# A change to a kernel

A Trainium2 kernel in Tile. Each change is traced through the code before it is run; then its result is given, and at the end why.

## The inputs

From the reference program:

~~~python
kernel_name = 'mk_cond_resid_d2_seqx_r4_6b2098'
_drawn_inputs = setup_inputs
def setup_inputs(seed: int=0):
    np.random.seed(seed)
    _w = jnp.asarray
    def _rec_inputs():
        import jax
        import jax.numpy as jnp
        _rk = jax.random.key(seed)
        x = -0.0003929 + 0.9999 * jax.random.normal(jax.random.fold_in(_rk, 1), (128, 64, 256), jnp.float32)
        _lenS = 64 - jax.random.randint(jax.random.fold_in(_rk, 7), (128,), 0, max(1, 64 // 4) + 1, jnp.int32)
        _lenS2 = 64 - jax.random.randint(jax.random.fold_in(_rk, 8), (128,), 0, max(1, 64 // 4) + 1, jnp.int32)
        itok_B_0_2 = jax.random.randint(jax.random.fold_in(_rk, 11), (128,), 0, 3, jnp.int32)
        condB_zX = jax.random.uniform(jax.random.fold_in(_rk, 12), (128,), jnp.float32, 0.0, 0.983423)
        condB_zY = jax.random.uniform(jax.random.fold_in(_rk, 13), (128,), jnp.float32, 0.0, 0.979075)
        condB_zR = jax.random.uniform(jax.random.fold_in(_rk, 14), (128,), jnp.float32, 0.0, 0.9968)
        return (x, itok_B_0_2, condB_zX, condB_zY, condB_zR)
    x, itok_B_0_2, condB_zX, condB_zY, condB_zR = _rec_inputs()
    def _L0_cond_setup():
        import jax, jax.numpy as jnp
        import numpy as np
        B, S, D, F, E = (8, 512, 256, 1024, 5)
        def _dense(x, wi_, wo_):
            return jax.nn.relu(x @ wi_) @ wo_
        key = jax.random.key(seed)
        ks = jax.random.split(key, 9)
        sc = 0.02
        return {'hidden_states': jax.random.normal(ks[0], (B, S, D), jnp.float32), 'type_label': jax.random.randint(ks[1], (B,), 0, E, jnp.int32), 'wi': jax.random.normal(ks[2], (E, D, F), jnp.float32) * sc, 'wo': jax.random.normal(ks[3], (E, F, D), jnp.float32) * sc, 'swi': jax.random.normal(ks[4], (2, D, F), jnp.float32) * sc, 'swo': jax.random.normal(ks[5], (2, F, D), jnp.float32) * sc, 'g1': jax.random.normal(ks[6], (3 * D, D), jnp.float32) * sc, 'g2': jax.random.normal(ks[7], (D, 3), jnp.float32) * sc}
    _L0_cond_all = _L0_cond_setup()
    _L0_cond_in = {k: v for k, v in _L0_cond_all.items() if k in ('wi', 'wo', 'swi', 'swo', 'g1', 'g2')}
    del _L0_cond_all
    def _L1_cond_setup():
        import jax, jax.numpy as jnp
        import numpy as np
        key = jax.random.key(seed)
        k1, k2, k3, k4 = jax.random.split(key, 4)
        B, H, W = (64, 256, 256)
        return {'y': jax.random.uniform(k1, (B, H, W), dtype=jnp.float32), 'zX': jax.random.uniform(k2, (B, 1), dtype=jnp.float32), 'zY': jax.random.uniform(k3, (B, 1), dtype=jnp.float32), 'zR': jax.random.uniform(k4, (B, 1), dtype=jnp.float32), 'dx': 1, 'dy': 1}
    _L1_cond_all = _L1_cond_setup()
    _L1_cond_in = {k: v for k, v in _L1_cond_all.items() if k in ()}
    del _L1_cond_all
    return {'x': x, 'itok_B_0_2': itok_B_0_2, 'condB_zX': condB_zX, 'condB_zY': condB_zY, 'condB_zR': condB_zR, 'L0_cond_wi': _L0_cond_in['wi'], 'L0_cond_wo': _L0_cond_in['wo'], 'L0_cond_swi': _L0_cond_in['swi'], 'L0_cond_swo': _L0_cond_in['swo'], 'L0_cond_g1': _L0_cond_in['g1'], 'L0_cond_g2': _L0_cond_in['g2']}
def setup_inputs(seed=0):
    import zlib
    import numpy as np
    out = dict(_drawn_inputs(seed))
    spreads = {}
    factors = {'L0_cond_g1': 8.0, 'L0_cond_g2': 8.0}
    for name, (base, spread) in spreads.items():
        noise = np.random.default_rng([zlib.crc32(name.encode()), seed]).standard_normal(out[name].shape)
        drawn = base * np.exp(spread * noise) if base else spread * noise
        out[name] = jnp.asarray(drawn.astype(out[name].dtype))
    for name, factor in factors.items():
        out[name] = (out[name] * factor).astype(out[name].dtype)
    return out
~~~

## The kernel

This version passes the check below. Parts that the changes do not touch are left out, as marked.

~~~python
from contextlib import ExitStack
import concourse.bass as bass
import concourse.tile as tile
from concourse import mybir
from concourse._compat import with_exitstack
from concourse.masks import make_identity
F32 = mybir.dt.float32
F32R = mybir.dt.float32r
I32 = mybir.dt.int32
AF = mybir.ActivationFunctionType
ALU = mybir.AluOpType
AX = mybir.AxisListType
SP = mybir.EngineType.SP
P = 128
B, S, D, F = 128, 64, 256, 1024
NE = 5
NF = F // P
NQ = NF // 2
NB = 4
NU = B // NB + NE * (NB - 1) // NB
NSLOT = NU * NB
NBIG = (B // NB - NE + 2) // 2
NSURE = B // NB + 1 - 2 * NBIG
GROUPS = [(2 * NB * g, 2 * NB) for g in range(NBIG)] + [(u * NB, NB) for u in range(2 * NBIG, NU)]
NG = len(GROUPS)
NRUN = NBIG + NSURE
ST = 4
NT = S // ST
NP = NT // 2
N = ST * B
# ... lines 31 to 33 left out
B11, B21, B22, T1, T2, T3, T4 = range(7)
@with_exitstack
def cond_resid_kernel(ctx: ExitStack, tc: tile.TileContext, xg, xs, xn, itok, z, we, ws, g1, g2, out):
    nc = tc.nc
    const = ctx.enter_context(tc.tile_pool(name="const", bufs=1))
    wpool = ctx.enter_context(tc.tile_pool(name="wpool", bufs=1))
    win = ctx.enter_context(tc.tile_pool(name="win", bufs=2))
    pool4 = ctx.enter_context(tc.tile_pool(name="pool4", bufs=25))
    small = ctx.enter_context(tc.tile_pool(name="small", bufs=16))
    opool = ctx.enter_context(tc.tile_pool(name="opool", bufs=4))
    ppool = ctx.enter_context(tc.tile_pool(name="ppool", bufs=6, space=bass.MemoryType.PSUM))
    pseed = ctx.enter_context(tc.tile_pool(name="pseed", bufs=2, space=bass.MemoryType.PSUM))
    dram = ctx.enter_context(tc.tile_pool(name="dram", bufs=1, space=bass.MemoryType.DRAM))
    eo_d = dram.tile([NSLOT * NT, ST * D], F32, name="eo_d")
    wi_d = [dram.tile([P, 2, 7, P], F32, name=f"wi_d{i}") for i in range(2 * NQ)]
    def psum(name):
        return ppool.tile([P, 512], F32, tag="ps", name=name)
    def seeded(name):
        return pseed.tile([P, 512], F32, tag="pb", name=name)
    def slot4(name, dtype=F32R):
        return pool4.tile([P, 2, 512], dtype, tag="t4", name=name)
    def slot2(name, dtype=F32):
        return small.tile([P, 512], dtype, tag="s2", name=name)
    def mm(out_ap, lhsT, rhs, start, stop):
        tc.keep_in_program_order(
            nc.tensor.matmul(out_ap, lhsT=lhsT, rhs=rhs, start=start, stop=stop, skip_group_check=True)
        )
    class Ordered:
        on = False
# ... lines 63 to 70 left out
    vec, act, gps = (Ordered(engine) for engine in (nc.vector, nc.scalar, nc.gpsimd))
    def in_order(on):
        Ordered.on = on
    def dma(dst, src):
        tc.keep_in_program_order(nc.sync.dma_start(dst, src))
    def split(dst_hi, dst_lo, src, lo_eng):
        act.activation(dst_hi, src, AF.Copy)
        lo_eng.tensor_tensor(dst_lo, src, dst_hi.bitcast(F32), ALU.subtract)
    wsr, wop, wip = {}, {}, {}
    def load_ws(u, c0=0, c1=512):
        if u not in wsr:
            wsr[u] = slot4(f"wsr{u}", F32)
        e, q = divmod(u, NQ)
        dma(wsr[u][:, :, c0:c1], ws[e, :, 2 * q : 2 * q + 2, c0:c1])
    def split_wo(u):
        wop[u] = wpool.tile([P, 2, 2, D], F32R, name=f"wo{u}")
        split(wop[u][:, :, 0, :], wop[u][:, :, 1, :], wsr[u][:, :, 256:512], vec)
    wsum = {}
    def sum_wi(u, eng):
        r = wsr[u]
        s = wsum[u] = slot2(f"wsum{u}")
        s1, s2, s3, s4 = (s[:, i * P : (i + 1) * P] for i in range(4))
        a11, a12, a21, a22 = (r[:, i, j * P : (j + 1) * P] for i in range(2) for j in range(2))
        eng.tensor_tensor(s1, a21, a22, ALU.add)
        eng.tensor_tensor(s2, s1, a11, ALU.subtract)
        eng.tensor_tensor(s3, a11, a21, ALU.subtract)
        eng.tensor_tensor(s4, a12, s2, ALU.subtract)
    def split_wi(u):
        r = wsr[u]
        w = win.tile([P, 2, 7, P], F32R, tag="w", name=f"wi{u}")
        a22, s = r[:, 1, P : 2 * P], wsum.pop(u)
        for b0, b1, src in ((A11, A22, r[:, 0, 0:256]), (A22, S1, a22), (S1, S4 + 1, s)):
            dst = w[:, :, b0:b1, :].rearrange("p h b c -> p h (b c)")
            split(dst[:, 0, :], dst[:, 1, :], src, vec)
        wip[u] = w
    def keep_wi(u):
        dma(wi_d[u], wip[u].bitcast(F32))
    def load_wi(n, q):
        u = (n % 2) * NQ + q
        w = win.tile([P, 2, 7, P], F32R, tag="w", name=f"wi{n}_{q}")
        dma(w.bitcast(F32), wi_d[u])
        wip[n * NQ + q] = w
    xraw, xop, xsum = {}, {}, {}
    def load_x(p, order=((0, 0), (1, 0), (0, 1), (1, 1))):
        for k, l in order:
            xraw[p, k, l] = slot2(f"xr{p}_{k}{l}")
            dma(xraw[p, k, l], xs[2 * p + l, :, k, :])
    def sum_x(p, i, eng):
        b11, b12, b21, b22 = (xraw[p, k, l] for k in range(2) for l in range(2))
        if i == T1:
            xsum[p, T1] = slot2(f"xt{p}_1")
            eng.tensor_tensor(xsum[p, T1], b12, b11, ALU.subtract)
        elif i == T2:
            xsum[p, T2] = slot2(f"xt{p}_2")
            eng.tensor_tensor(xsum[p, T2], b22, xsum[p, T1], ALU.subtract)
        elif i == T3:
            xsum[p, T3] = slot2(f"xt{p}_3")
            eng.tensor_tensor(xsum[p, T3], b22, b12, ALU.subtract)
        else:
            xsum[p, T4] = slot2(f"xt{p}_4")
            eng.tensor_tensor(xsum[p, T4], b21, xsum[p, T2], ALU.subtract)
    def split_x(p, i, eng):
        src = {B11: (0, 0), B21: (1, 0), B22: (1, 1)}
        src = xraw[(p,) + src[i]] if i in src else xsum[p, i]
        x = xop[p, i] = slot4(f"x{p}_{i}")
        split(x[:, 0, :], x[:, 1, :], src, eng)
    load_x(0, ((0, 0),))
    load_ws(0, 0, 256)
    load_x(0, ((1, 0),))
# ... lines 140 to 145 stand in the diff
    for i in range(2):
        pw = seeded(f"pm_idle{i}")
        for _ in range(NWARM // 2):
            mm(pw, idle[:, :P], idle, True, True)
    it_i = const.tile([P, 1], I32, name="it_i")
    nc.gpsimd.dma_start(it_i, itok)
    zt = const.tile([P, 3], F32, name="zt")
    g1t = opool.tile([P, ST + 2, D], F32, tag="yb", name="g1t")
    g2t = const.tile([P, 2, 3], F32, name="g2t")
    ident = const.tile([P, P], F32, name="ident")
    tab = const.tile([1, NSLOT + NU + 1], I32, name="tab")
    gidx = const.tile([P, NT], I32, name="gidx")
    gone = const.tile([P, 1], I32, name="gone")
    def order_batches():
        make_identity(nc, ident)
        tri = const.tile([P, P], F32, name="tri")
        gps.memset(tri, 1.0)
        gps.affine_select(
            out=tri, in_=tri, compare_op=ALU.is_gt, fill=0.0, base=0, pattern=[[1, P]], channel_multiplier=-1
        )
        ones = const.tile([P, P], F32, name="ones")
        gps.memset(ones, 1.0)
        io_i = const.tile([P, NSLOT], I32, name="io_i")
        gps.iota(io_i, pattern=[[1, NSLOT]], base=0, channel_multiplier=0)
# ... lines 170 to 172 left out
        gps.iota(bc_i, pattern=[[0, 1]], base=0, channel_multiplier=1)
# ... lines 174 to 181 left out
        pm = psum("pm_cnt")
        mm(pm[:, 0:NE], tri, oh, True, True)
        mm(pm[:, NE : 2 * NE], ones, oh, True, True)
# ... lines 185 to 187 left out
        vec.tensor_scalar(cnt, pm[:, NE : 2 * NE], float(NB - 1), None, ALU.add)
# ... lines 189 to 210 left out
        slot = const.tile([P, 1], F32, name="slot")
        vec.tensor_reduce(slot, rank, AX.X, ALU.add)
        gf = const.tile([P, NT], F32, name="gf")
        slot16 = const.tile([P, 1], F32, name="slot16")
        vec.tensor_scalar(slot16, slot, float(NT), None, ALU.mult)
        vec.tensor_scalar(gf, io[:, :NT], slot16, None, ALU.add)
        vec.tensor_copy(gidx, gf)
        vec.tensor_scalar(gone, gf[:, 0:1], float(ST), None, ALU.mult)
# ... lines 219 to 221 left out
        pm3 = psum("pm_perm")
        mm(pm3[0:1, 0:NSLOT], bc, own, True, True)
        vec.memset(tab, 0)
        vec.tensor_copy(tab[:, 0:NSLOT], pm3[0:1, 0:NSLOT])
        first = io[0:1, :].rearrange("p (g j) -> p g j", j=NB)[:, :, 0:1].rearrange("p g j -> p (g j)")
        ge = [const.tile([1, NU], F32, name=f"ge{i}") for i in range(2)]
        gt = const.tile([1, NU], F32, name="gt")
        vec.tensor_scalar(ge[0], first, base[0:1, 1:2], None, ALU.is_ge)
        vec.tensor_scalar(ge[1], first, base[0:1, NE : NE + 1], float(NE - 1), ALU.is_lt, ALU.mult)
        for e in range(2, NE):
            vec.tensor_scalar(gt, first, base[0:1, e : e + 1], None, ALU.is_ge)
            vec.tensor_add(ge[0], ge[0], gt)
        for e in range(NE + 1, 2 * NE):
            vec.tensor_scalar(gt, first, base[0:1, e : e + 1], None, ALU.is_ge)
# ... lines 236 to 238 left out
    def clear_spare():
        zero = pool4.tile([P, ST * D], F32, tag="t4", name="zero")
        vec.memset(zero, 0.0)
        r0, r1 = GROUPS[NRUN][0] * NT, NSLOT * NT
        for r in range(r0, r1, P):
            n = min(P, r1 - r)
            dma(eo_d[r : r + n, :], zero[:n, :])
# ... lines 246 to 249 left out
    def load_group_x(g):
        skip = "the table's entries are bounded on the chip"
        s0, n = GROUPS[g]
        xr = group_tile(g, [P, n, 2 * S], F32, f"gxr{g}")
        gval[g] = nc.values_load(
            tab[0:1, NSLOT + s0 // NB : NSLOT + s0 // NB + 1], engines=(SP,), min_val=0, max_val=NE - 1,
            skip_runtime_bounds_check_because=skip,
        )
        for j0 in range(0, n, NB):
            _, vals = nc.values_load_multi_w_load_instructions(
                tab[0:1, s0 + j0 : s0 + j0 + NB], engines=(SP,), min_val=0, max_val=B - 1,
                skip_runtime_bounds_check_because=skip,
            )
            for j in range(NB):
                dma(xr[:, j0 + j, :], xg[bass.ds(vals[j], 1), :, :].rearrange("o p k -> p (o k)"))
        gxr[g] = xr
    def load_group_w(g):
        for h in range(NQ):
            r = slot4(f"gwr{g}_{h}", F32)
            dma(r, we[bass.ds(gval[g], 1), :, 2 * h : 2 * h + 2, :].rearrange("o p f c -> p (o f) c"))
# ... lines 270 to 273 left out
    def load_first_group():
        load_group_x(0)
        for f in range(NF):
            graw[0, f] = slot2(f"gwr0_{f}")
            dma(graw[0, f], we[bass.ds(gval[0], 1), :, f, :].rearrange("o p c -> p (o c)"))
    def split_group_x(g):
        hi = group_tile(g, [P, 2, GROUPS[g][1], S], F32R, f"gxh{g}")
        lo = group_tile(g, [P, 2, GROUPS[g][1], S], F32R, f"gxl{g}")
        src = gxr.pop(g).rearrange("p j (k s) -> p k j s", k=2)
        act.activation(hi, src, AF.Copy)
        gps.tensor_tensor(lo, src, hi.bitcast(F32), ALU.subtract)
        gx[g] = (hi.rearrange("p k j s -> p k (j s)"), lo.rearrange("p k j s -> p k (j s)"))
    def split_group_w(g, f):
        w = slot4(f"gw{g}_{f}")
        split(w[:, 0, :], w[:, 1, :], graw[g, f], vec)
        gw[g, f] = w
    eot, yb, sh = {}, {}, {}
    wgt = const.tile([P, 3], F32, name="wgt")
    cz = const.tile([P, 3], F32, name="cz")
    gate_in = {}
    def gather(dst, src, idx):
        nc.gpsimd.indirect_dma_start(
            out=dst, out_offset=None, in_=src, in_offset=bass.IndirectOffsetOnAxis(ap=idx, axis=0)
        )
    def load_eo(t):
        eot[t] = pool4.tile([P, ST * D], F32, tag="t4", name=f"eo{t}")
        gather(eot[t], eo_d[:, :], gidx[:, t : t + 1])
    def load_y(t):
        yb[t] = opool.tile([P, ST + 2, D], F32, tag="yb", name=f"yb{t}")
        dma(yb[t][:, 2:, :], xn[:, t * ST : (t + 1) * ST, :])
    def load_gate():
        eog = small.tile([P, D], F32, tag="s2", name="eog")
        gather(eog, eo_d.rearrange("r (s d) -> (r s) d", d=D)[:, :], gone)
        gate_in["eo"] = eog
    def gate_shared():
        g = gate_in["s"] = small.tile([P, 4, P], F32, tag="s2", name="gis")
        pt = psum("pt_s")
        for i in range(4):
            tc.keep_in_program_order(
                nc.tensor.transpose(
                    pt[:, i * P : (i + 1) * P], sh[0, i // 2][:, 0, (i % 2) * P : (i % 2 + 1) * P], ident
# ... lines 315 to 317 left out
    def gate_expert():
        g = gate_in["e"] = small.tile([P, 2, P], F32, tag="s2", name="gie")
        pt = psum("pt_e")
# ... lines 321 to 325 left out
    def gate_hidden():
        gh = gate_in["h"] = small.tile([P, 2, P], F32, tag="s2", name="gh")
        ph = psum("pgh")
        src = [gate_in["e"][:, i, :] for i in range(2)] + [gate_in["s"][:, i, :] for i in range(4)]
        for m in range(2):
            for i in range(6):
                mm(ph[:, m * P : (m + 1) * P], g1t[:, i, m * P : (m + 1) * P], src[i], i == 0, i == 5)
        vec.tensor_scalar(gh.rearrange("p m c -> p (m c)"), ph[:, 0 : 2 * P], 0.0, None, ALU.max)
    def gate_weights():
        pl = psum("pl")
        for m in range(2):
            mm(pl[:, 0:3], gate_in["h"][:, m, :], g2t[:, m, :], m == 0, m == 1)
# ... lines 338 to 341 left out
        vec.tensor_scalar(nmx, nmx, -1.0, None, ALU.mult)
        act.activation(lg, lg, AF.Exp, bias=nmx)
        sm = const.tile([P, 1], F32, name="sm")
        vec.tensor_reduce(sm, lg, AX.X, ALU.add)
        vec.reciprocal(sm, sm)
        vec.tensor_scalar(wgt, lg, sm, None, ALU.mult)
    def step_factors():
        vec.tensor_add(cz[:, 0:1], zt[:, 0:1], zt[:, 1:2])
        vec.tensor_scalar(cz[:, 0:1], cz[:, 0:1], -2.0, 1.0, ALU.mult, ALU.add)
        vec.tensor_add(cz[:, 0:1], cz[:, 0:1], zt[:, 2:3])
        vec.tensor_scalar(cz[:, 1:2], zt[:, 2:3], -1.0, None, ALU.mult)
        vec.tensor_scalar(cz[:, 2:3], zt[:, 1:2], 2.0, None, ALU.mult)
    def add_y(t, src, j, rows):
        y = yb[t][:, 2 + rows[0] : 2 + rows[-1] + 1, :]
        vec.scalar_tensor_tensor(y, src, wgt[:, j : j + 1], y, ALU.mult, ALU.add)
    def start_y(t, half):
        e = eot[t].rearrange("p (s d) -> p s d", d=D)
        add_y(t, e[:, 2 * half : 2 * half + 2, :], 0, (2 * half, 2 * half + 1))
    def halo(t):
        if t == 0:
            act.activation(yb[0][:, 1:2, :], yb[0][:, 3:4, :], AF.Copy)
        else:
            act.activation(yb[t][:, 0:2, :], yb[t - 1][:, ST : ST + 2, :], AF.Copy)
    dif = {}
    def half_rows(t, half):
# ... lines 367 to 392 stand in the diff
    def begin_row(r):
        c = yb[NT - 1][:, r, :]
        a, q, zy[r] = (end_tile(f"end_{n}{r}") for n in "aqz")
# ... lines 396 to 403 stand in the diff
        vec.scalar_tensor_tensor(q, a, zt[:, 0:1], q, ALU.mult, ALU.add)
        if r == ST:
            part[r + 1] = end_tile("end_p")
            act.activation(part[r + 1], c, AF.Copy, scale=cz[:, 2:3])
        part[r] = q
        if r <= ST:
            gps.tensor_add(q, q, zy[r - 1])
    def end_row(r, queue):
        if r <= ST:
            gps.tensor_add(part[r], part[r], zy[r + 1])
        queue.dma_start(out[:, ST * (NT - 1) + r - 2, :], part[r])
    ha, hb, accs, late = {}, {}, {}, []
    def product(dst, w, i, x, start, stop):
        for j, (wp, xp) in enumerate(((0, 0), (0, 1), (1, 0))):
            mm(dst, w[:, wp, i, :], x[:, xp, :], start and j == 0, stop and j == 2)
    def hidden(store, key, src):
        h = slot4(f"h{key[0]}_{key[1]}{'ab'[store is hb]}")
        act.activation(h[:, 0, :], src, AF.Relu)
        vec.scalar_tensor_tensor(h[:, 1, :], src, 0.0, h[:, 0, :].bitcast(F32), ALU.max, ALU.subtract)
        store[key] = h
    def run(work):
        for w in work:
            w()
    def finish_late():
        run(late)
        late.clear()
    def unit(n, q, gaps, hooks):
        p, e = divmod(n, 2)
        w = wip.pop(n * NQ + q)
        f = 2 * q
        pa = psum(f"pa{n}_{q}")
        pb = seeded(f"pb{n}_{q}")
        product(pa, w, A11, xop[p, B11], True, False)
        act.activation(pb, pa, AF.Copy)
        finish_late()
        run(gaps[0])
        run(hooks[0])
        product(pb, w, S2, xop[p, T2], False, False)
        product(pa, w, A12, xop[p, B21], False, True)
        u2 = slot2(f"u2_{n}_{q}")
        act.activation(u2, pb, AF.Copy)
        hidden(ha, (n, f), pa)
        run(gaps[1])
        run(hooks[1])
        product(pb, w, S3, xop[p, T3], False, False)
        pd = psum(f"pd{n}_{q}")
        product(pd, w, S1, xop[p, T1], True, False)
        u3 = slot2(f"u3_{n}_{q}")
        act.activation(u3, pb, AF.Copy)
        c22 = slot2(f"c22_{n}_{q}")
        vec.tensor_tensor(c22, pd, u3, ALU.add)
        run(gaps[2])
        run(hooks[2])
        product(pb, w, A22, xop[p, T4], False, True)
        product(pd, w, S4, xop[p, B22], False, True)
        hidden(hb, (n, f + 1), c22)
        hidden(ha, (n, f + 1), pb)
# ... lines 461 to 496 stand in the diff
        def one(f):
            key = n, l, i
            if key not in accs:
                accs[key] = ppool.tile([P, 2, D], F32, tag="ps", name=f"acc{n}_{l}{i}")
            h, wo = store[n, f], wop[e * NQ + f // 2][:, f % 2, :, :]
            cols = slice(i * P, (i + 1) * P)
            if wide and n == 2 * NP - 1:
                for j in range(2):
                    mm(accs[key][:, 0, :], h[:, 0, cols], wo[:, j, :], f == 0 and j == 0, False)
            elif wide:
                mm(accs[key], h[:, 0, cols], wo, f == 0, False)
            else:
                mm(accs[key][:, 0, :], h[:, 1, cols], wo[:, 0, :], False, f == NF - 1)
                if f == NF - 1:
                    evacuate(n, l, i)
# ... lines 512 to 517 stand in the diff
    def evacuate(n, l, i):
        p, e = divmod(n, 2)
        t = 2 * p + l
        acc = accs.pop((n, l, i))
        if p == 0:
            if (t, e) not in sh:
                sh[t, e] = pool4.tile([P, ST, D], F32, tag="t4", name=f"sh{t}_{e}")
            o = sh[t, e][:, i, :]
            act.activation(o, acc[:, 0, :], AF.Copy)
            vec.tensor_add(o, acc[:, 1, :], o)
        else:
            for half in (0,) if n == 2 * NP - 1 else (1, 0):
                add_y(t, acc[:, half, :], 1 + e, (i, i))
    def shared_item(n, before, bg):
# ... lines 532 to 574 stand in the diff
        begin_row(ST + 1)
        end_row(ST + 1, nc.sync)
        end_row(ST, nc.scalar)
    hbuf, gacc, total = {}, {}, []
    def up(g, f):
        w, (xh, xl), cols = gw[g, f], gx[g], GROUPS[g][1] * S
        ps = (seeded if f % 2 and cols == 512 else psum)(f"up{g}_{f}")
        todo = [(k, wp, xx) for k in range(2) for wp, xx in ((0, xh), (0, xl), (1, xh))]
        for i, (k, wp, xx) in enumerate(todo):
            mm(ps[:, :cols], w[:, wp, k * P : (k + 1) * P], xx[:, k, :], i == 0, i == len(todo) - 1)
        hi = slot2(f"gh{g}_{f}", F32R)
        lo = slot2(f"gl{g}_{f}", F32R) if cols == 512 else hi[:, 256:512]
        act.activation(hi[:, :cols], ps[:, :cols], AF.Relu)
        vec.scalar_tensor_tensor(
            lo[:, :cols], ps[:, :cols], 0.0, hi[:, :cols].bitcast(F32), ALU.max, ALU.subtract
        )
        hbuf[g, f] = hi, lo
    def down(g, fs):
        w = [gw.pop((g, f)) for f in fs]
        m = GROUPS[g][1] * S // P
        h = [hbuf.pop((g, f)) for f in fs]
        if fs[0] == 0:
            gacc[g] = [ppool.tile([P, 2, D], F32, tag="ps", name=f"gacc{g}_{i}") for i in range(m)]
        for i in range(m):
            for j, f in enumerate(fs):
                mm(gacc[g][i], h[j][0][:, i * P : (i + 1) * P], w[j][:, :, 256:512], f == 0, False)
        for i in range(m):
            for j, f in enumerate(fs):
                mm(gacc[g][i][:, 0, :], h[j][1][:, i * P : (i + 1) * P], w[j][:, 0, 256:512], False, f == NF - 1)
            if fs[-1] == NF - 1:
                store_group(g, i)
        if fs[-1] == NF - 1:
            del gacc[g]
    def store_group(g, i):
        acc = gacc[g][i]
        o = small.tile([P, D], F32, tag="s2", name=f"ge{g}_{i}")
        if g < NRUN - 1:
            act.activation(o, acc[:, 0, :], AF.Copy)
            vec.tensor_add(o, acc[:, 1, :], o)
        else:
            both = small.tile([P, 2, D], F32, tag="s2", name=f"gb{g}_{i}")
            act.activation(both, acc, AF.Copy)
            gps.tensor_add(o, both[:, 0, :], both[:, 1, :])
        r0 = GROUPS[g][0] * S + i * P
        rows = eo_d.rearrange("r (s d) -> (r s) d", d=D)[r0 : r0 + P, :]
        dma(rows, o)
    def ahead(g, f):
        if g >= NRUN:
            return
        if f == 0:
            if g == NRUN - 3:
                slots = nc.values_load(
                    tab[0:1, NSLOT + NU : NSLOT + NU + 1], min_val=0, max_val=NSLOT,
                    skip_runtime_bounds_check_because="the table's entries are bounded on the chip",
                )
                total.append(slots)
            if g + 1 < NRUN:
# ... lines 632 to 637 stand in the diff
            if f == 4:
                split_group_x(g + 1)
            split_group_w(g + 1, f)
        elif f < 7:
            if f < 4:
                sum_x(1, T1 + f, gps)
            split_x(1, (B11, B21, T2, T3, T1, T4, B22)[f], vec)
    def stream(g0, g1):
        steps = [(g, tuple(range(f, f + LAG))) for g in range(g0, g1) for f in range(0, NF, LAG)]
        for i in range(len(steps) + 1):
            if i < len(steps):
                for f in steps[i][1]:
                    ahead(steps[i][0], f)
                    up(steps[i][0], f)
            if i >= 1:
                down(*steps[i - 1])
# ... lines 654 to 683 stand in the diff
        (3, 0): [load_first_group],
        (NQ, 0): [lambda: split_group_x(0)] + [lambda f=f: split_group_w(0, f) for f in range(FIRST)],
# ... lines 686 to 694 stand in the diff
            split_group_x(g)
            for f in range(NF):
                split_group_w(g, f)
            stream(g, g + 1)
    def ahead_w(n):
        return {
            (q, 3): [lambda m=n + (q + 2) // NQ, r=(q + 2) % NQ: load_wi(m, r)]
            for q in range(NQ)
            if n * NQ + q + 2 < 2 * NP * NQ
        }
    def join(*parts):
        bg = {}
        for part in parts:
# ... lines 708 to 793 stand in the diff
    import numpy as np
    from concourse.bass_utils import run_bass_kernel_spmd
    x = np.asarray(x)
    def weights(wi, wo):
        wi, wo = np.asarray(wi), np.asarray(wo)
        e = wi.shape[0]
        a = wi.reshape(e, 2, P, NF, P).transpose(0, 2, 3, 1, 4).reshape(e, P, NF, 2 * P)
        b = wo.reshape(e, NF, P, D).transpose(0, 2, 1, 3)
        return np.ascontiguousarray(np.concatenate([a, b], axis=-1))
    arrays = {
        "xg": np.ascontiguousarray(x.reshape(B, S, 2, P).transpose(0, 3, 2, 1)).reshape(B, P, 2 * S),
        "xs": np.ascontiguousarray(x.reshape(B, NT, ST, 2, P).transpose(1, 4, 3, 2, 0)).reshape(NT, P, 2, ST * B),
        "xn": np.ascontiguousarray(x),
        "itok": np.ascontiguousarray(np.asarray(itok_B_0_2).reshape(B, 1)),
        "z": np.ascontiguousarray(np.stack([np.asarray(v) for v in (condB_zX, condB_zY, condB_zR)], axis=1)),
        "we": weights(L0_cond_wi, L0_cond_wo),
        "ws": weights(L0_cond_swi, L0_cond_swo),
        "g1": np.ascontiguousarray(np.asarray(L0_cond_g1).reshape(6, P, D).transpose(1, 0, 2)),
        "g2": np.ascontiguousarray(np.asarray(L0_cond_g2).reshape(2, P, 3).transpose(1, 0, 2)),
    }
    nc = bacc.Bacc("TRN2", target_bir_lowering=False, num_devices=1)
    args = [
        nc.dram_tensor(f"{n}_in", a.shape, mybir.dt.from_np(a.dtype), kind="ExternalInput").ap()
        for n, a in arrays.items()
    ]
    args.append(nc.dram_tensor("y_out", (B, S, D), F32, kind="ExternalOutput").ap())
# ... lines 820 to 823 left out
~~~

## The check

Each version is built for the chip and then run in the instruction-level simulator with its race detector on. The run must end, and the outputs must be finite and agree with the reference within bounds. A version can fail by a data race, a semaphore race, a deadlock, NaN or inf, wrong values, a read of memory that it has not written, or a refusal by the build. The simulator fills memory that was never written with NaN and refuses most reads of bytes that still belong to an earlier tile. Tile gives a tile its slot at its first write; tiles of one tag take their slots in the order in which the code first writes them, while other ready work may be reordered; a deadlock over slots is found when the kernel is built. The race detector takes semaphore waits and drains, with what follows from them, as order. Queue order serves between TensorE's matmuls and transposes, except in the row-tile case below; on another engine it does not order a compute instruction's write after an earlier compute instruction's read, whatever the distance. It also counts as data races, when nothing orders them, two engines on one PSUM bank and 32-partition quadrant, reads included; two matmuls from different row tiles of one tiling mode into one bank and quadrant; and two Pool instructions in which different Q7 cores both read or both write the same 16 partitions, the cores being counted from each operand's start partition. A wait on an engine's compute instruction covers its earlier compute instructions. Most reads of SBUF or PSUM bytes last written under another tensor's name are refused, padding included.

## Change 1, to the kernel above

~~~diff
--- before.py
+++ after.py
@@ -140,6 +140,7 @@
     load_x(0, ((0, 1), (1, 1)))
     load_ws(0, 256, 512)
     load_ws(1)
+    load_ws(2)
     in_order(True)
     idle = small.tile([P, 512], mybir.dt.bfloat16, tag="s2", name="idle")
     vec.memset(idle, 0.0)
@@ -367,26 +368,42 @@
         if t == 0:
             return (2, 2) if half == 0 else (4, 1)
         return (1 + 2 * half, 2)
-    def diffuse_a(t, half):
+    def edges(dst, c, eng):
+        if eng is act:
+            act.activation(dst[..., 0 : D : D - 1], c[..., 1 : D - 1 : D - 3], AF.Copy, scale=2.0)
+        else:
+            eng.tensor_scalar(dst[..., 0 : D : D - 1], c[..., 1 : D - 1 : D - 3], 2.0, None, ALU.mult)
+    def diffuse_a(t, half, edge=None):
         y = yb[t]
         r0, n = half_rows(t, half)
         c = y[:, r0 : r0 + n, :]
         a, b, q = (small.tile([P, 2, D], F32, tag="s2", name=f"l{k}{t}_{r0}") for k in "abq")
-        dif[t, half] = a, b, q
+        dif[t, half] = a[:, :n, :], b[:, :n, :], q[:, :n, :], c
         gps.tensor_tensor(a[:, :n, 1 : D - 1], c[:, :, 0 : D - 2], c[:, :, 2:D], ALU.add)
-        gps.tensor_scalar(a[:, :n, 0 : D : D - 1], c[:, :, 1 : D - 1 : D - 3], 2.0, None, ALU.mult)
-        gps.tensor_tensor(
-            b[:, :n, :], y[:, r0 - 1 : r0 - 1 + n, :], y[:, r0 + 1 : r0 + 1 + n, :], ALU.add
-        )
+        edges(a[:, :n, :], c, edge or gps)
+        gps.tensor_tensor(b[:, :n, :], y[:, r0 - 1 : r0 - 1 + n, :], y[:, r0 + 1 : r0 + 1 + n, :], ALU.add)
         act.activation(q[:, :n, :], c, AF.Identity, bias=cz[:, 0:1], scale=cz[:, 1:2])
-    def diffuse_b(t, half):
+    def diffuse_b(t, half, step):
+        a, b, q, c = dif[t, half]
+        if step == 0:
+            vec.tensor_mul(q, q, c)
+        elif step == 1:
+            vec.scalar_tensor_tensor(q, a, zt[:, 0:1], q, ALU.mult, ALU.add)
+        else:
+            vec.scalar_tensor_tensor(q, b, zt[:, 1:2], q, ALU.mult, ALU.add)
+            diffuse_end(t, half)
+    def diffuse_end(t, half):
+        a, b, q, c = dif.pop((t, half))
         r0, n = half_rows(t, half)
-        a, b, q = dif.pop((t, half))
-        vec.tensor_mul(q[:, :n, :], q[:, :n, :], yb[t][:, r0 : r0 + n, :])
-        vec.scalar_tensor_tensor(q[:, :n, :], a[:, :n, :], zt[:, 0:1], q[:, :n, :], ALU.mult, ALU.add)
-        vec.scalar_tensor_tensor(q[:, :n, :], b[:, :n, :], zt[:, 1:2], q[:, :n, :], ALU.mult, ALU.add)
         s0 = ST * t + r0 - 2
-        dma(out[:, s0 : s0 + n, :], q[:, :n, :])
+        dma(out[:, s0 : s0 + n, :], q)
+    def diffuse_b_shared(t, half):
+        a, b, q, c = dif[t, half]
+        vec.tensor_mul(q, q, c)
+        for v, j in ((a, 0), (b, 1)):
+            act.activation(v, v, AF.Copy, scale=zt[:, j : j + 1])
+            gps.tensor_add(q, q, v)
+        diffuse_end(t, half)
     part, zy = {}, {}
     def end_tile(name):
         return small.tile([P, D], F32, tag="s2", name=name)
@@ -396,8 +413,8 @@
         last = r == ST + 1
         act.activation(q, c, AF.Identity, bias=cz[:, 0:1], scale=cz[:, 1:2])
         act.activation(zy[r], c, AF.Copy, scale=zt[:, 1:2])
-        (vec if last else gps).tensor_tensor(a[:, 1 : D - 1], c[:, 0 : D - 2], c[:, 2:D], ALU.add)
-        gps.tensor_scalar(a[:, 0 : D : D - 1], c[:, 1 : D - 1 : D - 3], 2.0, None, ALU.mult)
+        vec.tensor_tensor(a[:, 1 : D - 1], c[:, 0 : D - 2], c[:, 2:D], ALU.add)
+        edges(a, c, act)
         vec.tensor_mul(q, q, c)
         if last:
             vec.tensor_add(q, q, part[r])
@@ -461,36 +478,44 @@
         vec.tensor_tensor(pd, pd, u2, ALU.add)
         late.append(lambda: hidden(hb, (n, f), pd))
         run(hooks[3])
-    def plain_unit():
-        r = wsr[0]
-        w = slot4("wi_plain").rearrange("p h c -> p (h c)").rearrange("p (h f k c) -> p h f k c", h=2, f=2, k=2)
+    def plain_units():
         x12 = slot4("x12")
-        dst = [w[:, h, :, :, :].rearrange("p f k c -> p f (k c)") for h in range(2)]
+        w = []
+        def weights(u):
+            w.append(slot4(f"wi_plain{u}").rearrange("p h c -> p (h c)").rearrange("p (h f c) -> p h f c", h=2, f=2))
+            split(w[u][:, 0, :, :], w[u][:, 1, :, :], wsr[u][:, :, 0:256], vec)
+        def tile(u, l):
+            x = (xop[0, B11], xop[0, B21]) if l == 0 else (x12, xop[0, B22])
+            ps = [psum(f"pu{u}{l}{f}") for f in range(2)]
+            for k in range(2):
+                for j, (wp, xp) in enumerate(((0, 0), (0, 1), (1, 0))):
+                    for f in range(2):
+                        mm(
+                            ps[f], w[u][:, wp, f, k * P : (k + 1) * P], x[k][:, xp, :], k + j == 0, k == 1 and j == 2
+                        )
+            return [lambda f=f: hidden((ha, hb)[l], (0, 2 * u + f), ps[f]) for f in range(2)]
         split_x(0, B11, vec)
-        split(dst[0], dst[1], r[:, :, 0:256], vec)
+        weights(0)
         split_x(0, B21, vec)
         split(x12[:, 0, :], x12[:, 1, :], xraw[0, 0, 1], vec)
         split_x(0, B22, vec)
+        weights(1)
+        run(tile(0, 0))
+        split_wo(0)
+        run(tile(0, 1))
         for i in (T1, T2, T3, T4):
-            sum_x(0, i, gps)
-        split_wo(0)
-        sum_wi(1, vec)
-        x = {(0, 0): xop[0, B11], (1, 0): xop[0, B21], (0, 1): x12, (1, 1): xop[0, B22]}
-        for l in range(2):
-            ps = [psum(f"pu{l}{f}") for f in range(2)]
-            for k in range(2):
-                for j, (wp, xp) in enumerate(((0, 0), (0, 1), (1, 0))):
-                    for f in range(2):
-                        mm(ps[f], w[:, wp, f, k, :], x[k, l][:, xp, :], k + j == 0, k == 1 and j == 2)
-            for f in range(2):
-                if l == 0:
-                    hidden(ha, (0, f), ps[f])
-                else:
-                    late.append(lambda f=f, ps=ps: hidden(hb, (0, f), ps[f]))
-            if l == 0:
-                split_wi(1)
-                keep_wi(1)
-                split_x(0, T2, vec)
+            sum_x(0, i, vec)
+        wide, narrow = tile_a(0, 0)
+        run(tile(1, 0))
+        run(wide)
+        split_wo(1)
+        sum_wi(2, vec)
+        split_wi(2)
+        keep_wi(2)
+        split_x(0, T2, vec)
+        split_x(0, T3, vec)
+        late.extend(tile(1, 1))
+        run(narrow)
     def row_work(n, l, i, fs, wide):
         p, e = divmod(n, 2)
         store = (ha, hb)[l]
@@ -512,6 +537,8 @@
         return [lambda f=f: one(f) for f in fs]
     def tile_a(n, q):
         fs = (2 * q, 2 * q + 1)
+        if n == 2 * NP - 1:
+            return [[w for f in fs for i in range(ST) for w in row_work(n, 0, i, (f,), wide)] for wide in (True, False)]
         return [[w for i in range(ST) for w in row_work(n, 0, i, fs, wide)] for wide in (True, False)]
     def tile_b(n, rows, fs=range(NF)):
         return [[w for i in rows for w in row_work(n, 1, i, fs, wide)] for wide in (True, False)]
@@ -532,43 +559,52 @@
         last, first = n == 2 * NP - 1, n == 0
         for q in range(NQ):
             hooks = [bg.get((q, j), []) for j in range(4)]
-            if q == 0:
+            if first and q < 2:
+                gaps = None
+            elif q == 0:
                 wide, narrow = before
                 gaps = [wide[: len(wide) // 2], wide[len(wide) // 2 :], narrow]
             else:
                 wide, narrow = tile_a(n, q - 1)
                 gaps = [wide[:5], wide[5:], narrow]
             if first and q == 0:
-                plain_unit()
-            else:
+                plain_units()
+            elif not first or q > 1:
                 unit(n, q, gaps, hooks)
         wide, narrow = tile_a(n, NQ - 1)
+        if last:
+            finish_late()
+            run(wide)
+            run(narrow)
+            end_rows(n)
+            return None
         run(row_work(n, 1, 0, range(NF - 2), True))
         finish_late()
         run(wide)
         run(narrow)
         run(bg.get((NQ, 0), []))
         rest = row_work(n, 1, 0, (NF - 2, NF - 1), True)
-        if last:
-            end_rows(n, rest)
-            return None
         w1, _ = tile_b(n, (1,))
         run(rest + w1 + tile_b(n, (0, 1))[1])
         run(bg.get((NQ, 1), []))
         return tile_b(n, (2, 3))
-    def end_rows(n, rest):
+    def end_rows(n):
         t = NT - 1
-        halo(t)
+        zy[0] = end_tile("end_z0")
         for half in range(2):
-            diffuse_a(t - 1, half)
-        zy[0] = end_tile("end_z0")
+            diffuse_a(t - 1, half, act)
+            if half == 0:
+                halo(t)
         act.activation(zy[0], yb[t][:, 0, :], AF.Copy, scale=zt[:, 1:2])
+        diffuse_b(t - 1, 0, 0)
+        diffuse_b(t - 1, 0, 1)
         for i in range(ST):
             wide, narrow = tile_b(n, (i,))
-            run(rest if i == 0 else wide)
+            run(wide)
             run(narrow)
-            if i < 2:
-                diffuse_b(t - 1, i)
+            if i == 0:
+                diffuse_b(t - 1, 0, 2)
+                diffuse_b_shared(t - 1, 1)
             begin_row(i + 1)
             if i > 0:
                 end_row(i, nc.sync)
@@ -632,6 +668,9 @@
                 load_group(g + 1)
             if g == NRUN - 2:
                 load_x(1)
+            if g == NRUN - 1:
+                load_wi(2, 0)
+                load_wi(2, 1)
         if g == 0 and f + FIRST < NF:
             split_group_w(0, f + FIRST)
         if g + 1 < NRUN:
@@ -654,30 +693,31 @@
     FIRST = 4
     def prepare(u):
         return [lambda: sum_wi(u, gps), lambda: split_wo(u), lambda: split_wi(u), lambda: keep_wi(u)]
-    def first_again():
-        sum_wi(0, gps)
-        split_wi(0)
-        keep_wi(0)
-        wip.pop(0)
+    def again(u):
+        sum_wi(u, gps)
+        split_wi(u)
+        keep_wi(u)
+        wip.pop(u)
     ordering = order_batches()
     def order():
         next(ordering, None)
     bg = {
-        (1, 0): [lambda: split_x(0, T3, vec), lambda: load_ws(2)],
-        (1, 1): [lambda: split_x(0, T1, vec), lambda: split_x(0, T4, vec), lambda: in_order(False)],
-        (1, 2): [lambda: split_wo(1), lambda: load_ws(3)] + prepare(2),
-        (1, 3): [order, first_again],
-        (2, 0): [lambda: load_ws(4)],
-        (2, 2): [order] + prepare(3),
-        (3, 0): [lambda: load_ws(5)],
-        (3, 2): [order] + prepare(4),
+        (2, 0): [lambda: split_x(0, T1, vec), lambda: load_ws(3)],
+        (2, 1): [lambda: split_x(0, T4, vec), lambda: split_wo(2)],
+        (2, 2): prepare(3),
+        (2, 3): [order, lambda: load_ws(4)],
+        (3, 0): [lambda: again(0), lambda: load_ws(5)],
+        (3, 2): prepare(4),
+        (NQ, 0): [order],
     }
     left = shared_item(0, ([], []), bg)
     bg = {
         (0, 0): [lambda: load_ws(6)],
         (0, 2): prepare(5),
         (1, 0): [lambda: load_ws(7)],
+        (1, 1): [order],
         (1, 2): prepare(6),
+        (1, 3): [lambda: again(1)],
         (2, 0): [clear_spare, lambda: dma(g1t, g1), lambda: dma(g2t, g2)],
         (2, 1): [lambda: dma(zt, z)],
         (2, 2): prepare(7),
@@ -686,9 +726,8 @@
     }
     wide, narrow = shared_item(1, left, bg)
     run(wide + narrow)
+    in_order(False)
     stream(0, NRUN)
-    load_wi(2, 0)
-    load_wi(2, 1)
     for g in range(NRUN, NG):
         with tc.If(total[0] > GROUPS[g][0]):
             load_group(g)
@@ -708,86 +747,97 @@
             for k, v in part.items():
                 bg.setdefault(k, []).extend(v)
         return bg
-    def next_x(p):
+    def next_x(p, late_sums=False):
         if p == NP:
             return {}
         s = {i: [lambda i=i: sum_x(p, i, gps)] for i in (T1, T2, T3, T4)}
         x = {i: [lambda i=i: split_x(p, i, gps if i in (B11, B21, B22) else vec)] for i in range(7)}
+        if late_sums:
+            return {
+                (1, 0): [lambda: load_x(p)],
+                (2, 1): s[T1] + s[T2],
+                (2, 2): s[T3],
+                (2, 3): s[T4] + x[B11],
+                (3, 0): x[T2],
+                (3, 1): x[B21] + x[T3],
+                (3, 2): x[T1],
+                (3, 3): x[T4],
+                (NQ, 0): x[B22],
+            }
         return {
-            (0, 2): [lambda: load_x(p)],
-            (1, 1): s[T1],
-            (1, 2): s[T2],
-            (2, 0): s[T3] + x[B11],
-            (2, 1): s[T4] + x[B21],
-            (2, 2): x[T2],
+            (1, 0): [lambda: load_x(p)],
+            (2, 0): s[T1] + s[T2],
+            (2, 1): s[T3],
+            (2, 2): s[T4] + x[B11],
+            (2, 3): x[T2] + x[B21],
             (3, 0): x[T3],
             (3, 1): x[T1],
             (3, 2): x[T4],
-            (NQ, 0): x[B22],
+            (3, 3): x[B22],
         }
-    def diffusion(t, q):
-        return {
-            (q, 0): [lambda: halo(t)] + [lambda: diffuse_a(t, 0)],
-            (q, 1): [lambda: diffuse_a(t, 1)],
-            (q, 2): [lambda: diffuse_b(t, 0)],
-            (q, 3): [lambda: diffuse_b(t, 1)],
-        }
+    def at(k, *work):
+        return {divmod(k, 4): list(work)}
+    def diffusion(t, k, halves=(0, 1)):
+        parts = []
+        for j, half in enumerate(halves):
+            i = k + 3 * j
+            if half == 0:
+                parts.append(at(i, lambda: halo(t)))
+            parts.append(at(i, lambda half=half: diffuse_a(t, half)))
+            for step in range(3):
+                parts.append(at(i + 2 + step, lambda half=half, step=step: diffuse_b(t, half, step)))
+        return join(*parts)
+    def starts(t, k, apart=1):
+        return join(*(at(k + apart * half, lambda half=half: start_y(t, half)) for half in range(2)))
+    def scale_shared(t, j):
+        act.activation(sh[t, j], sh[t, j], AF.Copy, scale=wgt[:, 1 + j : 2 + j])
+    def add_shared(t, j):
+        gps.tensor_add(yb[t][:, 2:, :], yb[t][:, 2:, :], sh[t, j])
+    in_order(True)
     left = [], []
     for p in range(1, NP):
         ta, tb = 2 * p, 2 * p + 1
         for e in range(2):
             n = 2 * p + e
             parts = [ahead_w(n)]
-            if e == 0:
-                starts = {
-                    (0, 0): [lambda: load_y(ta), lambda: load_y(tb), lambda: load_eo(ta), lambda: load_eo(tb)],
-                    (2, 1): [lambda: start_y(ta, 0)],
-                    (2, 2): [lambda: start_y(ta, 1)],
-                    (3, 1): [lambda: start_y(tb, 0)],
-                    (3, 2): [lambda: start_y(tb, 1)],
-                }
-                if p == 1:
-                    load_gate()
-                    starts = {
-                        (0, 0): [lambda: load_y(ta), lambda: load_y(tb), lambda: load_eo(ta), lambda: load_eo(tb)],
-                        (0, 1): [gate_shared],
-                        (1, 0): [step_factors],
-                        (2, 2): [gate_expert],
-                        (3, 1): [gate_hidden],
-                        (3, 2): [gate_weights],
-                        (3, 3): [lambda t=t, h=h: start_y(t, h) for t in (ta, tb) for h in range(2)],
-                    }
-                else:
-                    parts.append(diffusion(ta - 2, 1))
-                parts.append(starts)
+            loads = {t: [lambda t=t: load_y(t), lambda t=t: load_eo(t)] for t in (ta, tb)}
+            if n == 2:
+                load_gate()
+                parts.append(at(0, *loads[ta], *loads[tb]))
+                parts.append(at(1, gate_shared))
+                parts.append(at(4, step_factors))
+                parts.append(at(10, gate_expert))
+                parts.append(at(13, gate_hidden))
+                parts.append(at(14, gate_weights))
+                parts.append(starts(ta, 15, 0))
+                parts.append(starts(tb, 16, 0))
+            elif n == 3:
+                for i in range(4):
+                    parts.append(at(i, lambda i=i: scale_shared(i // 2, i % 2)))
+                parts.append(at(3, *(lambda t=t: load_y(t) for t in range(2)), *(lambda t=t: load_eo(t) for t in range(2))))
+                for i in range(4):
+                    parts.append(at(4 + i, lambda i=i: add_shared(i // 2, i % 2)))
+                parts.append(starts(0, 7))
+                parts.append(starts(1, 9))
+                parts.append(diffusion(0, 10))
+                parts.append(next_x(2, True))
+            elif n == 4:
+                parts.append(at(0, *loads[ta]))
+                parts.append(diffusion(1, 1))
+                parts.append(at(6, *loads[tb]))
+                parts.append(diffusion(2, 7))
+                parts.append(starts(ta, 14))
+                parts.append(starts(tb, 16, 0))
+            elif e == 0:
+                parts.append(at(0, *loads[ta], *loads[tb]))
+                parts.append(diffusion(ta - 2, 2))
+                parts.append(starts(ta, 10))
+                parts.append(starts(tb, 13))
             else:
+                parts.append(diffusion(ta - 1, 2))
                 parts.append(next_x(p + 1))
-                if p == 1:
-                    def scale(t, j):
-                        act.activation(sh[t, j], sh[t, j], AF.Copy, scale=wgt[:, 1 + j : 2 + j])
-                    def sums(t, j):
-                        gps.tensor_add(yb[t][:, 2:, :], yb[t][:, 2:, :], sh[t, j])
-                    parts.append(
-                        {
-                            (0, 0): [lambda: load_y(0), lambda: load_y(1), lambda: scale(0, 0)],
-                            (0, 1): [lambda: scale(0, 1)],
-                            (0, 2): [lambda: load_eo(0), lambda: load_eo(1), lambda: scale(1, 0)],
-                            (0, 3): [lambda: scale(1, 1)],
-                            (1, 0): [lambda: sums(0, 0)],
-                            (1, 1): [lambda: sums(0, 1), lambda: start_y(0, 0)],
-                            (1, 2): [lambda: sums(1, 0), lambda: start_y(0, 1)],
-                            (1, 3): [lambda: sums(1, 1), lambda: start_y(1, 0)],
-                            (2, 0): [lambda: start_y(1, 1), lambda: halo(0), lambda: diffuse_a(0, 0)],
-                            (2, 1): [lambda: diffuse_a(0, 1)],
-                            (2, 2): [lambda: diffuse_b(0, 0)],
-                            (2, 3): [lambda: diffuse_b(0, 1)],
-                        }
-                    )
-                    parts.append(diffusion(1, 3))
-                else:
-                    parts.append(diffusion(ta - 1, 1))
             if n == 2 * NP - 1:
-                parts.append({(2, 3): [lambda: halo(ta), lambda: in_order(True)]})
+                parts.append(at(12, lambda: halo(ta)))
             left = shared_item(n, left, join(*parts))
 def kernel(x, itok_B_0_2, condB_zX, condB_zY, condB_zR, L0_cond_wi, L0_cond_wo, L0_cond_swi, L0_cond_swo, L0_cond_g1, L0_cond_g2):
     import concourse.bacc as bacc
~~~

### Trace

1. Hunks in order.
 - Start: `load_ws(2)` added (tag "t4", 25 slots).
 - `edges`, `diffuse_a`, `diffuse_b` in three steps, `diffuse_b_shared`: "s2" tiles, `out` rows, engine choice.
 - `begin_row`: the sum moves to vec, the edges to act.
 - `plain_unit` becomes `plain_units`: hidden blocks 0 to 3 of item 0, PSUM tag "ps" (6 banks), `wi_plain0/1`, `x12`, splits for u = 0, 1, 2.
 - `tile_a`: per-f order in the last item.
 - `shared_item`: skips units 0 and 1 of item 0; new tail for the last item.
 - `end_rows`: reordered.
 - `ahead`: `load_wi(2, 0)` and `load_wi(2, 1)` move into the stream (tag "w", 2 slots).
 - `again(u)` replaces `first_again`; hook tables are rewritten; `in_order(False)` moves from item 0's hook (1, 1) to after item 1.
 - `next_x`, `diffusion`, `starts`, `scale_shared` and `add_shared` are rescheduled; `in_order(True)` now covers items 2 onward.

2. New operands. In `edges`, `c[..., 1 : D - 1 : D - 3]` has indices 1 and 254, and the destination `0 : D : D - 1` has 0 and 255. Two elements meet two elements on both engines, in SBUF with float32. In `diffuse_b_shared`, `scale=zt[:, j : j + 1]` is a [P, 1] operand, which ACTIVATE accepts according to the Trainium skill's page on ScalarE. `dif` now stores views cut to `:n`, so the unused second row of a one-row half stays unread.

3. Who writes the operands before the first units? Unit (0, 2) pops `wip[2]`; `split_wi(2)` in `plain_units` fills it after `sum_wi(2, vec)`. `xop[0, T2]` and `xop[0, T3]` are split there as well, T1 by hook (2, 0) before `product(pd, w, S1, ...)`, and T4 by hook (2, 1) before `product(pb, w, A22, ...)`. `wop[0]` is split before `run(wide)`, `wop[1]` before unit 2's gaps, `wop[2]` at (2, 1), and `wop[3]` at (2, 2). Every one has a writer in time.

4. Are all eight `wi_d` tensors written before items 2 onward load them? `keep_wi` runs for 2 in `plain_units`, for 3 and 4 through `prepare`, for 0 through `again(0)` at (3, 0), for 5 and 6, for 1 through `again(1)` at item 1's (1, 3), and for 7. The set 0 to 7 is complete.

5. Tag "t4" near unit 3 of item 0: `wsr1`, `wsr4`, `wsr5`, seven `xop`, six to eight `hb`, two to four `ha`. That is at most 22 with both extremes, under 25. The earlier `wsr0` goes back at `again(0)`.

6. Tag "ps" in `plain_units`, 6 banks. `ps = [psum(f"pu{u}{l}{f}") for f in range(2)]` takes two per call.
 - `run(tile(0, 0))`: pu000, pu001, handed back by their `hidden` at once.
 - `run(tile(0, 1))`: pu010, pu011, likewise.
 - `run(tile(1, 0))`: pu100, pu101, likewise.
 - `run(wide)`: `tile_a(0, 0)` covers i = 0..3 with f = 0, 1. `if key not in accs` makes acc0_00 to acc0_03: four banks. They are handed back only by `evacuate`, which runs when `f == NF - 1`, that is f = 7, after unit 3.
 - `late.extend(tile(1, 1))`: pu110 and pu111 are written. Their readers, the two `hidden` lambdas, are only queued. Live now: 4 + 2 = 6.
 - `run(narrow)`: adds to existing accumulators and frees nothing.

7. The next "ps" tile. `shared_item(0)` does nothing for q = 1 and then calls `unit(0, 2, ...)`. Its first instruction is `product(pa, w, A11, xop[p, B11], True, False)`, the first write of pa0_2. It needs a seventh bank. The next ones are `act.activation(pb, pa, AF.Copy)` and only then `finish_late()`, whose `hidden` calls read pu110 and pu111 and would release them.

8. Does a steady unit have the same count? There `late` holds one `pd`: four accumulators, the old `pd` and the new `pa` make 6. The new `pd` is first written after `finish_late()`. That fits the 6 banks exactly. The former `plain_unit` also left two tiles in `late`, but no accumulator existed then, because `tile_a(0, 0)` ran in unit 1's gaps after `finish_late()`; the count was 2 + 1 = 3. The change alone brings 7.

9. Could the queued `hidden` calls run ahead of the copy on ScalarE? `hidden` starts with `act.activation(h[:, 0, :], src, AF.Relu)`, and `act` is an `Ordered` wrapper. `in_order(True)` is issued ahead of `vec.memset(idle, 0.0)`. The diff deletes `lambda: in_order(False)` from (1, 1), and the new `in_order(False)` follows item 1. So ordering is on, and the Relu reads must stay behind the copy of pa. The body of `Ordered` is left out; its switch and its use say that instructions keep program order while it is on.

10. The cycle: pa0_2's first matmul waits for a bank; the only banks that can come free first are pu110 and pu111, since the accumulators need f = 7, which TensorE reaches later in its kept order. Those two wait for `hidden` on act; that waits for `act.activation(pb, pa, AF.Copy)`; that waits for pa0_2's matmul. `seeded` tiles use another pool and give no bank. Nothing breaks the ring.

11. Remaining places, briefly. `load_wi(2, 0)` and `load_wi(2, 1)` come after item 1's last unit, so both "w" slots return. In `end_rows`, `diffuse_a(t - 1, 0)` is half 0 with rows 1 and 2 of `yb[t - 1]`, and `halo(t)` has run at hook 12 for the last item's `ta`; the final `halo(t)` precedes the copy into `zy[0]`. Neither is reached before step 10.

12. Weighing. The bank cycle in `unit(0, 2)` follows from fixed counts and fixed order and does not depend on timing, so it comes first, when the kernel is built and its slots are assigned. The one unseen piece is the `Ordered` body; if it let act move ahead, the ring would open. The forecast is a deadlock over the "ps" slots.

Verdict before the run: it deadlocks (chance of passing: 8 in 100).

### Result

The version deadlocked.

~~~text
DeadlockException: Deadlock detected!
Tile pa0_2_273 (needed by I-275, InstMatmult from kernel.py::59) is waiting for a slot of tag 'ps' of pool 'ppool' (bufs=6); all of that tag's slots are held by acc0_00_217, acc0_01_220, acc0_02_223, acc0_03_226, pu110_251, pu111_252.
If the tiles on a line above must be live at the same time, raise bufs= for their tag or give some of them another tag.
  line 870, in kernel: with tile.TileContext(nc) as tc:
~~~

## Trying a fix

Steps 6 to 10 found it: pa0_2 is the seventh "ps" tile, and all six slots are held by acc0_00 to acc0_03, pu110 and pu111. `late.extend(tile(1, 1))` set it off. Draining both pu tiles before `unit(0, 2)` keeps the early accumulators.

~~~diff
--- before.py
+++ after.py
@@ -515,5 +515,5 @@
         split_x(0, T2, vec)
         split_x(0, T3, vec)
-        late.extend(tile(1, 1))
+        run(tile(1, 1))
         run(narrow)
     def row_work(n, l, i, fs, wide):
~~~

Both `hidden` calls now precede the copy of pa0_2 on ScalarE, so pu110 and pu111 can return their banks. With four accumulators, pa0_2 makes five and pd0_2 six. Their two hb tiles come before `run(narrow)`, which takes no "t4" slot; about 19 of 25 are in use there. The rescheduled hooks, later "s2", "w" and "yb" slots and the left-out `order_batches` lines remain the main risk of a hidden second fault. Chance of passing: 76 in 100.

The patched version passed the check.

The run confirms that issuing both `hidden` calls before `unit(0, 2)` opens the ring, with no second fault in the check; the patched version was not run on a chip. It cures the fault and keeps the early accumulators. It gives up queueing these two calls behind the copy of pa into pb. Moving `finish_late()` to the start of `unit` is another place, but that would bind every unit.

## Why change 1 failed

A slot of `ppool` is free again only after the last reader of its tile, so, while `act` keeps program order, a tile whose readers stand in `late` counts as held at the next unit's first write. The limit comes from the pool's `bufs=6`. Before the change, unit 1 ran `finish_late()` before the gaps that opened the first accumulators, so queued tiles and accumulators did not meet there.

On a chip. The build stops while the instructions are being ordered, so no program exists and nothing reaches a chip.

The trace in hindsight. Steps 6 to 8 decide the case and hold: the message lists the six holders that step 6 counts, and names the tile of step 7. Steps 9 and 10 rest partly on the left-out body of `Ordered`; the deadlock agrees with the ScalarE order assumed there, though the message does not print that edge. The checks of steps 4, 5 and 11 were not reached by the failing version. The patched version passed, which agrees with them, but does not test the count of 22 in step 5 as a number.

To carry over. When a change keeps more tiles of a tag live, such as accumulators, while other tiles of that tag still have queued readers, count the live tiles, the queued ones and the next tile to be written against `bufs`, and check whether the queued readers are kept in order behind that tile's first write.
